# Hand-synchronised five-engine kernel for the whole recommendation tower: embedding gathers, bilinear pair interaction and three-layer head

A Trainium2 kernel in raw Bass, reviewed for correctness before it was run.

## The reference

~~~python
import numpy as np
import jax
import jax.numpy as jnp
def _softmax(x, axis=-1):
    return jax.nn.softmax(x, axis=axis)
def _gelu(x):
    return jax.nn.gelu(x, approximate=True)
def _silu(x):
    return jax.nn.silu(x)
def _sigmoid(x):
    return jax.nn.sigmoid(x)
def _layernorm(x, axis=-1, eps=1e-05):
    m = jnp.mean(x, axis=axis, keepdims=True)
    v = jnp.var(x, axis=axis, keepdims=True)
    return (x - m) / jnp.sqrt(v + eps)
def _scatter_add(tgt, idx, src, axis=0):
    return tgt.at[idx].add(src)
def _segment_sum(src, seg, n):
    return jax.ops.segment_sum(src, seg, n)
kernel_name = 'mk_dlrm_tower_d1_rec_r8_2623c5'
def setup_inputs(seed: int=0):
    np.random.seed(seed)
    _w = jnp.asarray
    def _rec_inputs():
        import jax
        import jax.numpy as jnp
        _tk = jax.random.key(seed)
        dense_ctx = jax.random.normal(jax.random.fold_in(_tk, 190), (512, 16), jnp.float32)
        ids = jnp.stack([jax.random.randint(jax.random.fold_in(_tk, 200 + f), (512,), 0, v, jnp.int32) for f, v in enumerate([125000, 12500, 1000, 1000, 1000, 125000, 1250, 12500, 1250, 12500, 12500, 125000, 1000, 12500, 1250, 12500, 1250, 1000, 1250, 1250, 1250, 1250, 1250, 1250, 1000, 1250, 12500, 1000, 1000, 1000, 1250, 1250, 1000, 1000, 1000, 1000, 1000, 1000, 1250, 1250])], axis=1)
        tbl_0 = 0.05 * jax.random.normal(jax.random.fold_in(_tk, 500 + 0), (125000, 64), jnp.float32)
        tbl_1 = 0.05 * jax.random.normal(jax.random.fold_in(_tk, 500 + 1), (12500, 64), jnp.float32)
        tbl_2 = 0.05 * jax.random.normal(jax.random.fold_in(_tk, 500 + 2), (1000, 64), jnp.float32)
        tbl_3 = 0.05 * jax.random.normal(jax.random.fold_in(_tk, 500 + 3), (1000, 64), jnp.float32)
        tbl_4 = 0.05 * jax.random.normal(jax.random.fold_in(_tk, 500 + 4), (1000, 64), jnp.float32)
        tbl_5 = 0.05 * jax.random.normal(jax.random.fold_in(_tk, 500 + 5), (125000, 64), jnp.float32)
        tbl_6 = 0.05 * jax.random.normal(jax.random.fold_in(_tk, 500 + 6), (1250, 64), jnp.float32)
        tbl_7 = 0.05 * jax.random.normal(jax.random.fold_in(_tk, 500 + 7), (12500, 64), jnp.float32)
        tbl_8 = 0.05 * jax.random.normal(jax.random.fold_in(_tk, 500 + 8), (1250, 64), jnp.float32)
        tbl_9 = 0.05 * jax.random.normal(jax.random.fold_in(_tk, 500 + 9), (12500, 64), jnp.float32)
        tbl_10 = 0.05 * jax.random.normal(jax.random.fold_in(_tk, 500 + 10), (12500, 64), jnp.float32)
        tbl_11 = 0.05 * jax.random.normal(jax.random.fold_in(_tk, 500 + 11), (125000, 64), jnp.float32)
        tbl_12 = 0.05 * jax.random.normal(jax.random.fold_in(_tk, 500 + 12), (1000, 64), jnp.float32)
        tbl_13 = 0.05 * jax.random.normal(jax.random.fold_in(_tk, 500 + 13), (12500, 64), jnp.float32)
        tbl_14 = 0.05 * jax.random.normal(jax.random.fold_in(_tk, 500 + 14), (1250, 64), jnp.float32)
        tbl_15 = 0.05 * jax.random.normal(jax.random.fold_in(_tk, 500 + 15), (12500, 64), jnp.float32)
        tbl_16 = 0.05 * jax.random.normal(jax.random.fold_in(_tk, 500 + 16), (1250, 64), jnp.float32)
        tbl_17 = 0.05 * jax.random.normal(jax.random.fold_in(_tk, 500 + 17), (1000, 64), jnp.float32)
        tbl_18 = 0.05 * jax.random.normal(jax.random.fold_in(_tk, 500 + 18), (1250, 64), jnp.float32)
        tbl_19 = 0.05 * jax.random.normal(jax.random.fold_in(_tk, 500 + 19), (1250, 64), jnp.float32)
        tbl_20 = 0.05 * jax.random.normal(jax.random.fold_in(_tk, 500 + 20), (1250, 64), jnp.float32)
        tbl_21 = 0.05 * jax.random.normal(jax.random.fold_in(_tk, 500 + 21), (1250, 64), jnp.float32)
        tbl_22 = 0.05 * jax.random.normal(jax.random.fold_in(_tk, 500 + 22), (1250, 64), jnp.float32)
        tbl_23 = 0.05 * jax.random.normal(jax.random.fold_in(_tk, 500 + 23), (1250, 64), jnp.float32)
        tbl_24 = 0.05 * jax.random.normal(jax.random.fold_in(_tk, 500 + 24), (1000, 64), jnp.float32)
        tbl_25 = 0.05 * jax.random.normal(jax.random.fold_in(_tk, 500 + 25), (1250, 64), jnp.float32)
        tbl_26 = 0.05 * jax.random.normal(jax.random.fold_in(_tk, 500 + 26), (12500, 64), jnp.float32)
        tbl_27 = 0.05 * jax.random.normal(jax.random.fold_in(_tk, 500 + 27), (1000, 64), jnp.float32)
        tbl_28 = 0.05 * jax.random.normal(jax.random.fold_in(_tk, 500 + 28), (1000, 64), jnp.float32)
        tbl_29 = 0.05 * jax.random.normal(jax.random.fold_in(_tk, 500 + 29), (1000, 64), jnp.float32)
        tbl_30 = 0.05 * jax.random.normal(jax.random.fold_in(_tk, 500 + 30), (1250, 64), jnp.float32)
        tbl_31 = 0.05 * jax.random.normal(jax.random.fold_in(_tk, 500 + 31), (1250, 64), jnp.float32)
        tbl_32 = 0.05 * jax.random.normal(jax.random.fold_in(_tk, 500 + 32), (1000, 64), jnp.float32)
        tbl_33 = 0.05 * jax.random.normal(jax.random.fold_in(_tk, 500 + 33), (1000, 64), jnp.float32)
        tbl_34 = 0.05 * jax.random.normal(jax.random.fold_in(_tk, 500 + 34), (1000, 64), jnp.float32)
        tbl_35 = 0.05 * jax.random.normal(jax.random.fold_in(_tk, 500 + 35), (1000, 64), jnp.float32)
        tbl_36 = 0.05 * jax.random.normal(jax.random.fold_in(_tk, 500 + 36), (1000, 64), jnp.float32)
        tbl_37 = 0.05 * jax.random.normal(jax.random.fold_in(_tk, 500 + 37), (1000, 64), jnp.float32)
        tbl_38 = 0.05 * jax.random.normal(jax.random.fold_in(_tk, 500 + 38), (1250, 64), jnp.float32)
        tbl_39 = 0.05 * jax.random.normal(jax.random.fold_in(_tk, 500 + 39), (1250, 64), jnp.float32)
        _rk = jax.random.fold_in(_tk, 7)
        W_top1 = 0.0354441 * jax.random.normal(jax.random.fold_in(_tk, 801), (796, 512), jnp.float32)
        W_top2 = 0.0441942 * jax.random.normal(jax.random.fold_in(_tk, 802), (512, 256), jnp.float32)
        W_top3 = 0.0625 * jax.random.normal(jax.random.fold_in(_tk, 803), (256, 1), jnp.float32)
        b_top1 = jnp.zeros((512,), jnp.float32)
        b_top2 = jnp.zeros((256,), jnp.float32)
        return (dense_ctx, ids, tbl_0, tbl_1, tbl_2, tbl_3, tbl_4, tbl_5, tbl_6, tbl_7, tbl_8, tbl_9, tbl_10, tbl_11, tbl_12, tbl_13, tbl_14, tbl_15, tbl_16, tbl_17, tbl_18, tbl_19, tbl_20, tbl_21, tbl_22, tbl_23, tbl_24, tbl_25, tbl_26, tbl_27, tbl_28, tbl_29, tbl_30, tbl_31, tbl_32, tbl_33, tbl_34, tbl_35, tbl_36, tbl_37, tbl_38, tbl_39, W_top1, b_top1, W_top2, b_top2, W_top3)
    dense_ctx, ids, tbl_0, tbl_1, tbl_2, tbl_3, tbl_4, tbl_5, tbl_6, tbl_7, tbl_8, tbl_9, tbl_10, tbl_11, tbl_12, tbl_13, tbl_14, tbl_15, tbl_16, tbl_17, tbl_18, tbl_19, tbl_20, tbl_21, tbl_22, tbl_23, tbl_24, tbl_25, tbl_26, tbl_27, tbl_28, tbl_29, tbl_30, tbl_31, tbl_32, tbl_33, tbl_34, tbl_35, tbl_36, tbl_37, tbl_38, tbl_39, W_top1, b_top1, W_top2, b_top2, W_top3 = _rec_inputs()
    def _L0_rec_setup():
        import jax, jax.numpy as jnp
        import numpy as np
        def _pair_indices(num_fields):
            i_idx, j_idx = np.triu_indices(num_fields, k=1)
            return (jnp.asarray(i_idx), jnp.asarray(j_idx))
        key = jax.random.key(seed)
        k1, k2 = jax.random.split(key)
        B, F, D = (256, 40, 64)
        P = F * (F - 1) // 2
        x = jax.random.normal(k1, (B, F, D), dtype=jnp.float32)
        W = jax.random.normal(k2, (P, D, D), dtype=jnp.float32) * (1.0 / np.sqrt(D))
        return {'x': x, 'W': W}
    _L0_rec_all = _L0_rec_setup()
    _L0_rec_in = {k: v for k, v in _L0_rec_all.items() if k in ('W',)}
    del _L0_rec_all
    return {'dense_ctx': dense_ctx, 'ids': ids, 'tbl_0': tbl_0, 'tbl_1': tbl_1, 'tbl_2': tbl_2, 'tbl_3': tbl_3, 'tbl_4': tbl_4, 'tbl_5': tbl_5, 'tbl_6': tbl_6, 'tbl_7': tbl_7, 'tbl_8': tbl_8, 'tbl_9': tbl_9, 'tbl_10': tbl_10, 'tbl_11': tbl_11, 'tbl_12': tbl_12, 'tbl_13': tbl_13, 'tbl_14': tbl_14, 'tbl_15': tbl_15, 'tbl_16': tbl_16, 'tbl_17': tbl_17, 'tbl_18': tbl_18, 'tbl_19': tbl_19, 'tbl_20': tbl_20, 'tbl_21': tbl_21, 'tbl_22': tbl_22, 'tbl_23': tbl_23, 'tbl_24': tbl_24, 'tbl_25': tbl_25, 'tbl_26': tbl_26, 'tbl_27': tbl_27, 'tbl_28': tbl_28, 'tbl_29': tbl_29, 'tbl_30': tbl_30, 'tbl_31': tbl_31, 'tbl_32': tbl_32, 'tbl_33': tbl_33, 'tbl_34': tbl_34, 'tbl_35': tbl_35, 'tbl_36': tbl_36, 'tbl_37': tbl_37, 'tbl_38': tbl_38, 'tbl_39': tbl_39, 'W_top1': W_top1, 'b_top1': b_top1, 'W_top2': W_top2, 'b_top2': b_top2, 'W_top3': W_top3, 'L0_rec_W': _L0_rec_in['W']}
def reference(dense_ctx, ids, tbl_0, tbl_1, tbl_2, tbl_3, tbl_4, tbl_5, tbl_6, tbl_7, tbl_8, tbl_9, tbl_10, tbl_11, tbl_12, tbl_13, tbl_14, tbl_15, tbl_16, tbl_17, tbl_18, tbl_19, tbl_20, tbl_21, tbl_22, tbl_23, tbl_24, tbl_25, tbl_26, tbl_27, tbl_28, tbl_29, tbl_30, tbl_31, tbl_32, tbl_33, tbl_34, tbl_35, tbl_36, tbl_37, tbl_38, tbl_39, W_top1, b_top1, W_top2, b_top2, W_top3, L0_rec_W):
    import jax
    import jax.numpy as jnp
    def _L0_rec_ref(x, W):
        import jax, jax.numpy as jnp
        import numpy as np
        def _pair_indices(num_fields):
            i_idx, j_idx = np.triu_indices(num_fields, k=1)
            return (jnp.asarray(i_idx), jnp.asarray(j_idx))
        B, F, D = x.shape
        i_idx, j_idx = _pair_indices(F)
        vi = x[:, i_idx, :]
        vj = x[:, j_idx, :]
        viW = jnp.einsum('bpd,pde->bpe', vi, W)
        out = jnp.einsum('bpe,bpe->bp', viW, vj)
        return out
    e = jnp.stack([tbl_0[ids[:, 0]], tbl_1[ids[:, 1]], tbl_2[ids[:, 2]], tbl_3[ids[:, 3]], tbl_4[ids[:, 4]], tbl_5[ids[:, 5]], tbl_6[ids[:, 6]], tbl_7[ids[:, 7]], tbl_8[ids[:, 8]], tbl_9[ids[:, 9]], tbl_10[ids[:, 10]], tbl_11[ids[:, 11]], tbl_12[ids[:, 12]], tbl_13[ids[:, 13]], tbl_14[ids[:, 14]], tbl_15[ids[:, 15]], tbl_16[ids[:, 16]], tbl_17[ids[:, 17]], tbl_18[ids[:, 18]], tbl_19[ids[:, 19]], tbl_20[ids[:, 20]], tbl_21[ids[:, 21]], tbl_22[ids[:, 22]], tbl_23[ids[:, 23]], tbl_24[ids[:, 24]], tbl_25[ids[:, 25]], tbl_26[ids[:, 26]], tbl_27[ids[:, 27]], tbl_28[ids[:, 28]], tbl_29[ids[:, 29]], tbl_30[ids[:, 30]], tbl_31[ids[:, 31]], tbl_32[ids[:, 32]], tbl_33[ids[:, 33]], tbl_34[ids[:, 34]], tbl_35[ids[:, 35]], tbl_36[ids[:, 36]], tbl_37[ids[:, 37]], tbl_38[ids[:, 38]], tbl_39[ids[:, 39]]], axis=1)
    z = _L0_rec_ref(e, L0_rec_W)
    z = z.reshape(z.shape[0], -1)
    h = jnp.concatenate([z, dense_ctx], axis=1)
    h = jnp.maximum(h @ W_top1 + b_top1, 0.0)
    h = jnp.maximum(h @ W_top2 + b_top2, 0.0)
    y = h @ W_top3
    return y
_drawn_inputs = setup_inputs
def setup_inputs(seed=0):
    import zlib
    import numpy as np
    out = dict(_drawn_inputs(seed))
    spreads = {'b_top1': (0.0, 0.1), 'b_top2': (0.0, 0.1)}
    factors = {}
    for name, (base, spread) in spreads.items():
        noise = np.random.default_rng([zlib.crc32(name.encode()), seed]).standard_normal(out[name].shape)
        drawn = base * np.exp(spread * noise) if base else spread * noise
        out[name] = jnp.asarray(drawn.astype(out[name].dtype))
    for name, factor in factors.items():
        out[name] = (out[name] * factor).astype(out[name].dtype)
    return out
~~~

## The kernel

A first version; none has passed the check yet.

The kernel gathers 40 embedding fields, transposes them to field-major form and computes all 780 bilinear pair interactions as 400 two-pair tiles. Each operand is split into a float32r high part and a remainder, so that fast matmuls keep near-fp32 accuracy. Products go through selector matmuls that sum over the embedding dimension and pack pairs into 128-row blocks. Rows of `W_top1` are gathered in the same packed order, so the head consumes the blocks directly. Every engine runs its own stream, ordered by explicit semaphores with rotating slots.

~~~python
from contextlib import ExitStack
import concourse.bass as bass
from concourse import mybir
F32 = mybir.dt.float32
F32R = mybir.dt.float32r
I32 = mybir.dt.int32
ALU = mybir.AluOpType
ACT = mybir.ActivationFunctionType
ROWS = 128
BANK = 512
FIELDS = 40
DIM = 64
BATCH = 512
DENSE = 16
BATCH_TILES = BATCH // ROWS
FIELD_PAIRS = FIELDS // 2
PAIRS = FIELDS * (FIELDS - 1) // 2
GROUP_SIZES = [4] * 6 + [8] * 2
ROUND = 4
QUAD = 32
GATHER_SLOTS = 4
RAW_SLOTS = 6
SPLIT_SLOTS = 4
Y_SLOTS = 3
P_SLOTS = 4
def pair_index(i, j):
    return i * FIELDS - i * (i + 1) // 2 + (j - i - 1)
class Plan:
    def __init__(self):
        self.tiles = []
        self.group_start = []
        a = 0
        for size in GROUP_SIZES:
            self.group_start.append(len(self.tiles) // ROUND)
            for i in range(a + size - 1):
                first = max(a, i + 1) // 2 * 2
                self.tiles += [(i, j) for j in range(first, a + size, 2)]
            a += size
        assert a == FIELDS and len(self.tiles) % ROUND == 0
        self.rounds = len(self.tiles) // ROUND
        self.halves = 2 * self.rounds
        self.group_start.append(self.rounds)
        self.rows = []
        block, fill, quad = 0, [0, 0, 0, QUAD], 0
        self.blocks = [[None] * ROWS]
        for q in range(DENSE):
            self.blocks[0][3 * QUAD + q] = PAIRS + q
        for i, j in self.tiles:
            n = 1 if i == j else 2
            free = [(quad + s) % 4 for s in range(4) if fill[(quad + s) % 4] + n <= QUAD]
            if not free:
                block, fill = block + 1, [0] * 4
                self.blocks.append([None] * ROWS)
                free = [quad]
            quad = free[0]
            row = fill[quad]
            self.rows.append((block, quad, row))
            for s in range(n):
                at = j + 1 if n == 1 else j + s
                self.blocks[block][quad * QUAD + row + s] = pair_index(i, at)
            fill[quad] += n
            quad = (quad + 1) % 4
        assert all(fill), "every quadrant of the last block must be written"
        self.block_last_half = [
            max(t for t in range(len(self.tiles)) if self.rows[t][0] == b) // 2 for b in range(len(self.blocks))
        ]
        self.split_round = []
        k = 0
        for g, size in enumerate(GROUP_SIZES):
            before = self.group_start[g] - (self.group_start[g - 1] if g else 0)
            m = size // 2
            for s in range(m):
                lead = 1 + (m - 1 - s) * min(3, before // m)
                self.split_round.append(max(0, self.group_start[g] - lead))
                k += 1
    def weight_runs(self, r):
        runs = []
        for s, (i, j) in enumerate(self.tiles[ROUND * r:ROUND * r + ROUND]):
            for e in range(2):
                p = max(0, pair_index(i, j + 1) - 1 + e)
                slot = 2 * s + e
                if runs and runs[-1][0] + runs[-1][1] == p:
                    runs[-1][1] += 1
                else:
                    runs.append([p, 1, slot])
        return runs
    def ops_of_half(self, h):
        (i0, j0), (i1, j1) = self.tiles[2 * h:2 * h + 2]
        return [(0, 2)] if j1 == j0 + 2 else [(0, 1), (1, 1)]
    def splits_on_pool(self, r):
        return r % 4 == 3 if r < 50 else r % 8 != 7
def dlrm_tower(nc, dense_ctx, ids, tables, W_top1, b_top1, W_top2, b_top2, W_top3, W, identity, selectors,
               w1_rows, out):
    plan = Plan()
    H1 = W_top1.shape[1]
    H2 = W_top2.shape[1]
    M1, M2 = H1 // ROWS, H2 // ROWS
    NBLK = len(plan.blocks)
    with ExitStack() as ctx:
        def sb(name, shape, dt=F32):
            return ctx.enter_context(nc.sbuf_tensor(name, shape, dt))
        def psum(name, shape):
            return ctx.enter_context(nc.psum_tensor(name, shape, F32))
        def sem(name):
            return ctx.enter_context(nc.semaphore(name))
        ids_sb = sb("ids_sb", [ROWS, BATCH_TILES, FIELDS], I32)
        w1_rows_sb = sb("w1_rows_sb", [ROWS, NBLK], I32)
        ident = sb("ident", [ROWS, ROWS])
        select = sb("select", [ROWS, 2, 2 * QUAD])
        dense = sb("dense", [ROWS, BATCH_TILES, QUAD])
        gathered = sb("gathered", [ROWS, GATHER_SLOTS, BATCH_TILES, 2 * DIM])
        x_full = sb("x_full", [ROWS, FIELD_PAIRS, BATCH])
        x_split = sb("x_split", [ROWS, FIELDS, BATCH], F32R)
        w_raw = sb("w_raw", [ROWS, RAW_SLOTS, 2 * ROUND, DIM])
        w_hi = sb("w_hi", [ROWS, SPLIT_SLOTS, ROUND * ROWS], F32R)
        w_lo = sb("w_lo", [ROWS, SPLIT_SLOTS, ROUND * ROWS], F32R)
        prod = sb("prod", [ROWS, P_SLOTS, 2, BATCH])
        zT = sb("zT", [ROWS, NBLK, BATCH])
        w1 = sb("w1", [ROWS, NBLK, H1])
        w2 = sb("w2", [ROWS, M1, H2])
        w3 = sb("w3", [ROWS, M2])
        b1 = sb("b1", [ROWS, M1])
        b2 = sb("b2", [ROWS, M2])
        h1 = x_full[:, 0:M1, :]
        h2 = x_full[:, M1:M1 + M2, :]
        y_row = x_full[0:1, M1 + M2, :]
        y_ps = psum("y_ps", [ROWS, Y_SLOTS, 2, BANK])
        z_ps = psum("z_ps", [ROWS, BANK])
        t_ps = psum("t_ps", [ROWS, BANK])
        h1_ps = [t_ps[:, :], y_ps[:, 0, 0, :], y_ps[:, 0, 1, :], y_ps[:, 1, 0, :]]
        h2_ps = [y_ps[:, 1, 1, :], y_ps[:, 2, 0, :]]
        out_ps = y_ps[0:1, 2, 1, :]
        assert M1 == len(h1_ps) and M2 == len(h2_ps)
        ids_loaded = sem("ids_loaded")
        tables_loaded = sem("tables_loaded")
        head_loaded = sem("head_loaded")
        dense_zeroed = sem("dense_zeroed")
        dense_loaded = sem("dense_loaded")
        w1_rows_loaded = sem("w1_rows_loaded")
        w1_loaded = sem("w1_loaded")
        fields_gathered = [sem(f"fields_gathered{s}") for s in range(GATHER_SLOTS)]
        fields_transposed = sem("fields_transposed")
        x_copied = sem("x_copied")
        x_ready = sem("x_ready")
        raw_loaded = [sem(f"raw_loaded{s}") for s in range(RAW_SLOTS)]
        hi_ready = sem("hi_ready")
        lo_ready_dve = sem("lo_ready_dve")
        lo_ready_pool = sem("lo_ready_pool")
        y_ready = sem("y_ready")
        prod_ready = sem("prod_ready")
        prod_used = sem("prod_used")
        z_summed = sem("z_summed")
        z_saved = sem("z_saved")
        h1_summed = sem("h1_summed")
        h1_ready = sem("h1_ready")
        h2_summed = sem("h2_summed")
        h2_ready = sem("h2_ready")
        out_summed = sem("out_summed")
        out_ready = sem("out_ready")
        out_stored = sem("out_stored")
        raw_count, issued = [], [0] * RAW_SLOTS
        runs = [plan.weight_runs(r) for r in range(plan.rounds)]
        for r in range(plan.rounds):
            issued[r % RAW_SLOTS] += 16 * 2 * len(runs[r])
            raw_count.append(issued[r % RAW_SLOTS])
        pool_rounds = [plan.splits_on_pool(r) for r in range(plan.rounds)]
        def wait_lo(engine, r):
            if pool_rounds[r]:
                engine.wait_ge(lo_ready_pool, sum(pool_rounds[:r + 1]))
            else:
                engine.wait_ge(lo_ready_dve, r + 1 - sum(pool_rounds[:r + 1]))
        def wait_lo_all(engine, r):
            on_pool = sum(pool_rounds[:r + 1])
            if on_pool:
                engine.wait_ge(lo_ready_pool, on_pool)
            if r + 1 - on_pool:
                engine.wait_ge(lo_ready_dve, r + 1 - on_pool)
        WEIGHT_LEAD = SPLIT_SLOTS - 1
        def weights_to_split(r):
            if r == 0:
                return range(min(WEIGHT_LEAD + 1, plan.rounds))
            return [r + WEIGHT_LEAD] if r + WEIGHT_LEAD < plan.rounds else []
        def fields_to_split(r):
            return [k for k in range(FIELD_PAIRS) if plan.split_round[k] == r]
        def split_lo(engine, c):
            slot = c % SPLIT_SLOTS
            return engine.tensor_tensor(
                w_lo[:, slot, :], w_raw[:, c % RAW_SLOTS, :, :].rearrange("p n e -> p (n e)"),
                w_hi[:, slot, :].bitcast(F32), ALU.subtract)
        block = ctx.enter_context(nc.Block())
        @block.sync
        def _(sp):
            sp.dma_start(ids_sb[:, :, :], ids.rearrange("(c p) f -> p c f", p=ROWS)).then_inc(ids_loaded, 16)
            for r in range(plan.rounds):
                slot = r % RAW_SLOTS
                if r >= RAW_SLOTS:
                    wait_lo_all(sp, r - RAW_SLOTS)
                for p, n, at in runs[r]:
                    for half in range(2):
                        sp.dma_start(w_raw[half * DIM:half * DIM + DIM, slot, at:at + n, :],
                                     W[p:p + n, :, :].rearrange("p d e -> d p e")).then_inc(raw_loaded[slot], 16)
            sp.wait_ge(out_ready, 1)
            sp.dma_start(out.rearrange("b o -> o b"), y_row).then_inc(out_stored, 16)
            sp.wait_ge(out_stored, 16)
        @block.gpsimd
        def _(pool):
            def gather_fields(k):
                slot = k % GATHER_SLOTS
                if k >= GATHER_SLOTS:
                    pool.wait_ge(fields_transposed, k - GATHER_SLOTS + 1)
                for f in range(2):
                    for c in range(BATCH_TILES):
                        field = 2 * k + f
                        nc.gpsimd.indirect_dma_start(
                            gathered[:, slot, c, f * DIM:f * DIM + DIM], None, tables[field][:, :],
                            bass.IndirectOffsetOnAxis(ap=ids_sb[:, c, field:field + 1], axis=0),
                        ).then_inc(fields_gathered[slot], 16)
            nc.gpsimd.memset(dense[:, :, :], 0.0).then_inc(dense_zeroed, 1)
            pool.wait_ge(ids_loaded, 16)
            for k in range(GATHER_SLOTS):
                gather_fields(k)
            for r in range(plan.rounds):
                for k in fields_to_split(r):
                    if k + GATHER_SLOTS < FIELD_PAIRS:
                        gather_fields(k + GATHER_SLOTS)
                for c in weights_to_split(r):
                    if pool_rounds[c]:
                        pool.wait_ge(hi_ready, c + 1)
                        split_lo(nc.gpsimd, c).then_inc(lo_ready_pool, 1)
                if r == plan.group_start[-2] + 4:
                    pool.wait_ge(w1_rows_loaded, 16)
                    for b in range(NBLK):
                        nc.gpsimd.indirect_dma_start(
                            w1[:, b, :], None, W_top1[:, :],
                            bass.IndirectOffsetOnAxis(ap=w1_rows_sb[:, b:b + 1], axis=0),
                        ).then_inc(w1_loaded, 16)
        @block.scalar
        def _(act):
            act.dma_start(ident[:, :], identity).then_inc(tables_loaded, 16)
            act.dma_start(select[:, :, :], selectors).then_inc(tables_loaded, 16)
            act.wait_ge(dense_zeroed, 1)
            act.dma_start(dense[:, :, 0:DENSE], dense_ctx.rearrange("(c p) q -> p c q", p=ROWS)).then_inc(
                dense_loaded, 16)
            act.dma_start(w1_rows_sb[:, :], w1_rows).then_inc(w1_rows_loaded, 16)
            act.dma_start(w2[:, :, :], W_top2.rearrange("(k p) n -> p k n", p=ROWS)).then_inc(head_loaded, 16)
            act.dma_start(w3[:, :], W_top3.rearrange("(k p) o -> p (k o)", p=ROWS),
                          allow_slow_non_contiguous=True).then_inc(head_loaded, 16)
            act.dma_start(b1[:, :], b_top1.rearrange("(k p) -> p k", p=ROWS),
                          allow_slow_non_contiguous=True).then_inc(head_loaded, 16)
            act.dma_start(b2[:, :], b_top2.rearrange("(k p) -> p k", p=ROWS),
                          allow_slow_non_contiguous=True).then_inc(head_loaded, 16)
            def save_z(b):
                act.wait_ge(z_summed, b + 1)
                nc.scalar.copy(zT[:, b, :], z_ps[:, :]).then_inc(z_saved, 1)
            saved = 0
            for r in range(plan.rounds):
                for k in fields_to_split(r):
                    act.wait_ge(fields_transposed, k + 1)
                    nc.scalar.copy(x_split[0:DIM, 2 * k, :], t_ps[0:DIM, :])
                    nc.scalar.copy(x_split[DIM:, 2 * k + 1, :], t_ps[DIM:, :])
                    nc.scalar.copy(x_full[:, k, :], t_ps[:, :]).then_inc(x_copied, 1)
                for c in weights_to_split(r):
                    act.wait_ge(raw_loaded[c % RAW_SLOTS], raw_count[c])
                    if c >= SPLIT_SLOTS:
                        act.wait_ge(y_ready, 2 * (c - SPLIT_SLOTS) + 2)
                    nc.scalar.copy(w_hi[:, c % SPLIT_SLOTS, :],
                                   w_raw[:, c % RAW_SLOTS, :, :].rearrange("p n e -> p (n e)")).then_inc(hi_ready, 1)
                while saved < NBLK and plan.block_last_half[saved] < 2 * r:
                    save_z(saved)
                    saved += 1
            while saved < NBLK:
                save_z(saved)
                saved += 1
            act.wait_ge(head_loaded, 64)
            for m in range(M1):
                act.wait_ge(h1_summed, m + 1)
                nc.scalar.activation(h1[:, m, :], h1_ps[m], ACT.Relu, bias=b1[:, m:m + 1]).then_inc(h1_ready, 1)
            for m in range(M2):
                act.wait_ge(h2_summed, m + 1)
                nc.scalar.activation(h2[:, m, :], h2_ps[m], ACT.Relu, bias=b2[:, m:m + 1]).then_inc(h2_ready, 1)
            act.wait_ge(out_summed, 1)
            nc.scalar.copy(y_row, out_ps).then_inc(out_ready, 1)
        @block.vector
        def _(dve):
            def products(h):
                dve.wait_ge(y_ready, h + 1)
                if h >= P_SLOTS:
                    dve.wait_ge(prod_used, h - P_SLOTS + 1)
                for t, n in plan.ops_of_half(h):
                    j = plan.tiles[2 * h + t][1]
                    last = nc.vector.tensor_tensor(
                        prod[:, h % P_SLOTS, t:t + n, :], y_ps[:, h % Y_SLOTS, t:t + n, :],
                        x_full[:, j // 2:j // 2 + n, :], ALU.mult)
                last.then_inc(prod_ready, 1)
            for r in range(plan.rounds):
                for k in fields_to_split(r):
                    dve.wait_ge(x_copied, k + 1)
                    nc.vector.tensor_tensor(x_split[DIM:, 2 * k, :], x_full[0:DIM, k, :],
                                            x_split[0:DIM, 2 * k, :].bitcast(F32), ALU.subtract)
                    nc.vector.tensor_tensor(x_split[0:DIM, 2 * k + 1, :], x_full[DIM:, k, :],
                                            x_split[DIM:, 2 * k + 1, :].bitcast(F32),
                                            ALU.subtract).then_inc(x_ready, 1)
                for c in weights_to_split(r):
                    if not pool_rounds[c]:
                        dve.wait_ge(hi_ready, c + 1)
                        split_lo(nc.vector, c).then_inc(lo_ready_dve, 1)
                products(2 * r)
                products(2 * r + 1)
        @block.tensor
        def _(pe):
            have = {"fields": 0}
            def transpose_fields(k):
                slot = k % GATHER_SLOTS
                pe.wait_ge(fields_gathered[slot], 16 * 2 * BATCH_TILES * (k // GATHER_SLOTS + 1))
                if k:
                    pe.wait_ge(x_copied, k)
                for c in range(BATCH_TILES):
                    last = nc.tensor.transpose(t_ps[:, c * ROWS:(c + 1) * ROWS], gathered[:, slot, c, :], ident[:, :])
                last.then_inc(fields_transposed, 1)
            def interact(h):
                r = h // 2
                if h % 2 == 0:
                    pe.wait_ge(hi_ready, r + 1)
                    wait_lo(pe, r)
                if h >= Y_SLOTS:
                    pe.wait_ge(prod_ready, h - Y_SLOTS + 1)
                for t in range(2):
                    i, j = plan.tiles[2 * h + t]
                    need = max(i, j + 1) // 2 + 1
                    if need > have["fields"]:
                        pe.wait_ge(x_ready, need)
                        have["fields"] = need
                    col = (2 * (h % 2) + t) * ROWS
                    for part, weights in enumerate((w_hi, w_lo)):
                        last = nc.tensor.matmul(y_ps[:, h % Y_SLOTS, t, :], weights[:, r % SPLIT_SLOTS, col:col + ROWS],
                                                x_split[:, i, :], start=(part == 0), stop=(part == 1))
                last.then_inc(y_ready, 1)
            opened = set()
            last_of = {(b, q): max(t for t, at in enumerate(plan.rows) if at[:2] == (b, q))
                       for b, q in {at[:2] for at in plan.rows}}
            def sum_rows(h):
                pe.wait_ge(prod_ready, h + 1)
                for t in range(2):
                    tile = 2 * h + t
                    i, j = plan.tiles[tile]
                    b, q, row = plan.rows[tile]
                    if b and not any((b, s) in opened for s in range(4)):
                        pe.wait_ge(z_saved, b)
                    last = nc.tensor.matmul(
                        z_ps[q * QUAD:(q + 1) * QUAD, :],
                        select[:, int(i == j), QUAD - 1 - row:2 * QUAD - 1 - row],
                        prod[:, h % P_SLOTS, t, :], start=(b, q) not in opened, stop=last_of[b, q] == tile)
                    opened.add((b, q))
                    if tile == max(last_of[b, s] for s in range(4) if (b, s) in last_of):
                        last.then_inc(z_summed, 1)
                last_tile_inc(last, h)
            def last_tile_inc(last, h):
                if plan.block_last_half.count(h):
                    pe.nop().then_inc(prod_used, 1)
                else:
                    last.then_inc(prod_used, 1)
            pe.wait_ge(tables_loaded, 32)
            pe.wait_ge(dense_loaded, 16)
            for c in range(BATCH_TILES):
                nc.tensor.matmul(z_ps[3 * QUAD:, c * ROWS:(c + 1) * ROWS], dense[:, c, :], ident[:, :],
                                 start=True, stop=True)
            opened.add((0, 3))
            for r in range(plan.rounds):
                for k in fields_to_split(r):
                    transpose_fields(k)
                interact(2 * r)
                interact(2 * r + 1)
                if r:
                    sum_rows(2 * r - 2)
                    sum_rows(2 * r - 1)
            def layer1(m, blocks):
                for b in blocks:
                    last = nc.tensor.matmul(h1_ps[m], w1[:, b, m * ROWS:(m + 1) * ROWS], zT[:, b, :],
                                            start=(b == 0), stop=(b == NBLK - 1))
                return last
            pe.wait_ge(w1_loaded, 16 * NBLK)
            pe.wait_ge(z_saved, NBLK - 1)
            layer1(0, range(NBLK - 1))
            sum_rows(plan.halves - 2)
            sum_rows(plan.halves - 1)
            for m in range(1, M1):
                layer1(m, range(NBLK - 1))
            pe.wait_ge(z_saved, NBLK)
            for m in range(M1):
                layer1(m, [NBLK - 1]).then_inc(h1_summed, 1)
            pe.wait_ge(head_loaded, 64)
            for m in range(M2):
                for k in range(M1):
                    if m == 0:
                        pe.wait_ge(h1_ready, k + 1)
                    last = nc.tensor.matmul(h2_ps[m], w2[:, k, m * ROWS:(m + 1) * ROWS], h1[:, k, :],
                                            start=(k == 0), stop=(k == M1 - 1))
                last.then_inc(h2_summed, 1)
            for k in range(M2):
                pe.wait_ge(h2_ready, k + 1)
                last = nc.tensor.matmul(out_ps, w3[:, k:k + 1], h2[:, k, :], start=(k == 0), stop=(k == M2 - 1))
            last.then_inc(out_summed, 1)
def kernel(**inputs):
    import numpy as np
    import concourse.bacc as bacc
    from concourse.bass_utils import run_bass_kernel_spmd
    plan = Plan()
    identity = np.eye(ROWS, dtype=np.float32)
    selectors = np.zeros((ROWS, 2, 2 * QUAD), np.float32)
    selectors[:DIM, 0, QUAD - 1] = 1.0
    selectors[DIM:, 0, QUAD] = 1.0
    selectors[DIM:, 1, QUAD - 1] = 1.0
    w1_rows = np.array([[b[p] or 0 for b in plan.blocks] for p in range(ROWS)], np.int32)
    nc = bacc.Bacc("TRN2", target_bir_lowering=False, num_devices=1)
    arrays = {}
    def given(name, array):
        array = np.ascontiguousarray(array)
        arrays[name] = array
        return nc.dram_tensor(name, array.shape, mybir.dt.from_np(array.dtype), kind="ExternalInput").ap()
    of = {name: given(f"in_{name}", a) for name, a in inputs.items()}
    tables = [of[f"tbl_{f}"] for f in range(FIELDS)]
    out = nc.dram_tensor("out_0", (BATCH, 1), F32, kind="ExternalOutput").ap()
    dlrm_tower(nc, of["dense_ctx"], of["ids"], tables, of["W_top1"], of["b_top1"], of["W_top2"], of["b_top2"],
               of["W_top3"], of["L0_rec_W"], given("identity", identity), given("selectors", selectors),
               given("w1_rows", w1_rows), out)
    r = run_bass_kernel_spmd(nc, [arrays], core_ids=[0])
    return r.results[0]["out_0"]
~~~

## The check

The check is the build for the chip, then a run in the instruction-level simulator with its race detector on. The run must end, and the outputs must be finite and agree with the reference within bounds. The ways it can end:

A. it passes
B. a data race: two accesses to the same memory (SBUF, PSUM or DRAM) that nothing orders, a PSUM bank conflict among them
C. a semaphore race: a wait that different increments can meet, or an increment or clear that is not ordered with a wait and can change what the wait sees
D. deadlock or hang: instructions wait on each other for ever, whether the build finds the cycle, the simulator stops, or the run times out
E. NaN or inf turns up in an output or on the way
F. wrong values: finite, but they differ from the reference by more than the check allows
G. a read of memory that was never written or still holds another tile's data, or an access out of bounds
H. the build refuses the kernel: no space, an operand or instruction that the hardware rules do not allow, or a check of the builder such as low-precision accumulation
I. the chip stops the program with an error

## The review, before the run

**Plan arithmetic.** Tiles per group are 4, 12, 20, 28, 36, 44, 112 and 144: 400 tiles, 100 rounds, 200 halves. Twenty tiles have `i == j` and give one pair each, and 380 give two, which makes 780. Block 0 holds 96 pair rows plus the dense quadrant. The other 684 rows need six more blocks, so `NBLK` is 7 and the last block reaches all four quadrants.

**Space.** The SBUF tensors add up to about 211,130 bytes per partition, against roughly 212,990 usable. It is tight but fits. PSUM uses 6 + 1 + 1 = 8 banks.

**Weights.**
- `w_raw`: SP calls `wait_lo_all(sp, r - RAW_SLOTS)`. The lo split follows `hi_ready`, so both readers are done. ACT waits for the full `raw_count[c]`, and the slot's next DMAs cannot start before that wait has passed.
- `w_hi`: ACT waits `y_ready` ≥ `2 * (c - SPLIT_SLOTS) + 2`, so both halves of round c-4 are finished. PE had waited for that round's lo, so the splitter's read is also finished.
- `w_lo`: ordered through `hi_ready`, even when Pool and DVE alternate. Each engine has its own lo semaphore.

**Fields.**
- `gathered` is refilled after `fields_transposed` reaches k-3. PE waits for 128 increments per use, which is all eight gathers.
- `t_ps` is rewritten after `x_copied` ≥ k, signalled by the last of ACT's three copies.
- Every field pair is split at or before round `group_start[g] - 1`. PE also waits on `x_ready`.
- In the DVE subtractions both SBUF inputs start on the same partition (0 or 64). Only the output moves to the other half.

**y_ps and prod.** `interact(h)` waits `prod_ready` ≥ h-2, which is right for three slots. `products(h)` waits `prod_used` ≥ h-3, right for four slots.

**Least trusted place.** At a block's last half, `prod_used` comes from `pe.nop().then_inc(prod_used, 1)`. The Trainium skill's "PSUM — Partial Sum Buffer" says a trailing nop's increment is not a completion signal, since the sequencer only waits for dispatch. It could fire while the selector matmul still reads `prod`, or ahead of an earlier matmul's increment.

The data stays protected by another edge. `products(h)` first waits `y_ready` ≥ h+1. PE issues `interact(h)` one round after `sum_rows(h - 4)`, and the skill's "TensorE: Matmul & The Clock Gate" says matmuls complete in program order. So `y_ready` alone proves that the slot's reader is done, and that the h-3 increments have been issued or completed. The remaining risk is a checker that objects to mixed sources on one semaphore.

**z_ps.** The first matmul of block b waits `z_saved` ≥ b. Each quadrant opens with its own `start`, and the zero region is per bank and quadrant, so quadrants do not disturb one another. `z_summed` rides on the block's last real matmul. ACT saves in the round in which PE finishes the block, and nothing ACT waits on earlier in that round lies beyond that PE point, so no cycle forms.

**Head.** `h1`, `h2` and `y_row` overwrite `x_full` only after PE has seen all 200 `prod_ready`. The reused y banks are written after the same wait. The seven head outputs occupy seven distinct banks.

**Uninitialised data.** `dense` is memset before its partial load. Every round's runs fill all eight raw slots; the junk half of an `i == j` tile is finite and its selector is zero. Unused block rows are zero against row 0 of `W_top1`.

**Indices.** The selector window `QUAD - 1 - row` puts the ones at `row` and `row + 1`. `x_full[:, j // 2]` matches the two partition halves. The batch order `c*128 + p` is the same for gathers and dense.

**Build.** The 32-row outputs at PSUM partition 96, the Pool subtract into float32r and the size-1 merge in `"(k p) o -> p (k o)"` are plausible, but only a build settles them.

A 0.51, B 0.08, C 0.18, D 0.02, E 0.01, F 0.04, G 0.02, H 0.13, I 0.01

Forecast: A.

## The result

The version passed the check.

## Why

No earlier try and no run with a part left out is shown. The single pass shows that the build accepted the kernel, the detector raised nothing and the values agreed. The reasons below come from tracing the code.

**The nop on `prod_used`.** At a block's last half, `pe.nop().then_inc(prod_used, 1)` may count before the selector matmul has finished reading `prod`. `products(h)` overwrites the slot that `sum_rows(h - 4)` reads, but it first executes `dve.wait_ge(y_ready, h + 1)`. For h = 2r and h = 2r+1, PE issues `sum_rows(h - 4)` in round r-1, and `interact(h)` follows in round r. Matmuls finish in program order, so `y_ready` already covers the read.

With `P_SLOTS = 3` this cover would be lost for odd h. `products(2r + 1)` would need `sum_rows(2r - 2)`, which comes after `interact(2r + 1)`. At a block-final half the nop would then be the only edge (not run).

**Weight slots.** ACT rewrites `w_hi` only after `act.wait_ge(y_ready, 2 * (c - SPLIT_SLOTS) + 2)`, so both halves of round c-4 are done. PE had waited for that round's lo split, so the splitter's read is over too. The next lo split follows `hi_ready`, which also orders a DVE write of a `w_lo` slot against a Pool write of the same slot. A wait one half shorter would let ACT overwrite weights that the second half still needs (not run).

**Shared DMA semaphores.** Each `raw_loaded` slot mixes several DMAs, but ACT waits for the cumulative total `raw_count[c]`. SP refills the slot only after `wait_lo_all(sp, r - RAW_SLOTS)`, so increments of two rounds never mix. Likewise `16 * 2 * BATCH_TILES` is 128, the count of one field pair's eight gathers.

**The `z_ps` bank.** Up to four quadrants accumulate at once in one bank. Each opens with `start=(b, q) not in opened` (block 0's dense quadrant is written by matmuls with `start=True`), and a start clears the written bits of its own bank and quadrant only. A new block waits for `pe.wait_ge(z_saved, b)`. ACT saves in the round in which PE ends the block; of its earlier waits in round r, `y_ready` ≥ 2r was met by PE in round r-1, `fields_transposed` is met by the transposes that open PE's round r, and the DMAs behind `raw_loaded` wait for the lo split of weight round r-3, which PE has already waited for, so no cycle closes.

**Head reuse.** `layer1(0, range(NBLK - 1))` writes `t_ps` before the last `sum_rows`. That is safe because PE has by then waited `x_ready` up to 20, DVE had waited `x_copied` up to 20, and ACT's reads of `t_ps` precede that. The y banks and `x_full` are reused only after `sum_rows(plan.halves - 1)` has waited for 200 products.

**Packing and values.** Blocks lose at most four rows each, so blocks 0 to 5 hold between 713 and 736 pairs. The last block holds 44 to 67, and `NBLK` is 7. The window from `QUAD - 1 - row` puts the ones in columns `row` and `row + 1`. For `i == j` the second selector drops the junk half. Both parts of the weights meet both parts of x, so all four cross products are summed.

**Not settled.** The pass does not tell whether the detector ordered the nop case through `y_ready` or through the nop itself. Nor does it give the error margin of the float32r split.

## On a chip

By the Trainium skill's "PSUM — Partial Sum Buffer", a trailing nop's increment is no completion signal, so on a chip `prod` is kept safe by `y_ready` and the in-order completion of matmuls, as traced in the code. Nothing shown measures the float32r split on silicon, nor the kernel's speed there.

## The review in hindsight

The forecast was right. The deciding step was to look past the nop: "So `y_ready` alone proves that the slot's reader is done". It placed `sum_rows(h - 4)` one round ahead of `interact(h)`, which turned the worst-looking line into a redundant wait. Closing it so firmly for the data, yet leaving 0.18 on C, reflected doubt about the checker and not about the kernel.

There are two small flaws. "Every field pair is split at or before round `group_start[g] - 1`" fails for the first group: its start is 0, and `max(0, self.group_start[g] - lead)` puts its fields in round 0. This does no harm, because PE transposes before `interact(0)` and waits for `x_ready`.

The head paragraph covers the y banks but not `t_ps`, which `layer1(0, range(NBLK - 1))` writes before the last product wait. The chain through `x_ready` and `x_copied` closes that.

## What to carry to other kernels

When an increment sits on a sequencer-only instruction such as a nop (not a drain), with no drain or covering wait of that engine before it, do not count it as completion; look for another wait that covers the same read, and work out the slot count at which that cover ends. When several DMAs share a semaphore, check that the wait asks for the full total and that the next batch cannot start before all the counted DMAs have landed. When accumulation groups that each open with their own start are open at once in one PSUM bank, check that no two of them share a 32-partition quadrant.
